# A change to a kernel

A Trainium2 kernel in raw Bass for eight cores. Each change is traced through the code before it is run; then its result is given, and at the end why.

## The inputs

The reference program's inputs, by name, type and shape, before any split over the cores:

~~~text
x: float32 [32, 256, 256]
cond_1024: float32 [32, 256]
L0_cond_router_w: float32 [8, 256]
L0_cond_router_t_w: float32 [8, 256]
L0_cond_router_bias: float32 [8]
L0_cond_sw1: float32 [512, 256]
L0_cond_sw3: float32 [512, 256]
L0_cond_sw2: float32 [256, 512]
L0_cond_rw1: float32 [8, 128, 256]
L0_cond_rw2: float32 [8, 256, 128]
L1_cond_Wx: float32 [256, 256]
L1_cond_Wh: float32 [256, 256]
L1_cond_b: float32 [256]
~~~

## The kernel

This version passes the check below. Parts that the changes do not touch are left out, as marked.

~~~python
from contextlib import ExitStack
import concourse.bass as bass
from concourse import mybir
F32 = mybir.dt.float32
F32R = mybir.dt.float32r
F16 = mybir.dt.float16
ALU = mybir.AluOpType
ACT = mybir.ActivationFunctionType
AX = mybir.AxisListType
P = 128
CORES = 8
BATCH, TIME, DIM = 32, 256, 256
SEQS = BATCH // CORES
EXPERTS = 8
HIDDEN_SHARED = 512
KT = DIM // P
STEPS = 64
CHUNKS = TIME // STEPS
TOK = STEPS * SEQS
SHARED = HIDDEN_SHARED // P
BLOCKS = SHARED + EXPERTS
TILES = 2 * SHARED + EXPERTS
EPS = 1e-9
Z_SCALE = 2.0 ** 8
COND = 0
RW = COND + KT * SEQS
RT = RW + KT * EXPERTS
RB = RT + KT * EXPERTS
RANK = RB + EXPERTS
EYE = RANK + EXPERTS
WH = EYE + P
S_COLS = WH + KT * DIM
TILES_OF = TOK // P
FIRST_TILES, ALL_TILES = TILES_OF, CHUNKS * TILES_OF
LATER_TILES = ALL_TILES - FIRST_TILES
LOGIT_OPS, GATE_OPS, ROUTER_OPS = 1, 23, 24
UP_BANKS = 3
UNITS = ("T0 T1 T2 T3 T4 T5 D0 T6 T7 D1 T8 D2 T9 D3 T10 T11 D4 T12 D5 T13 D6 T14 D7 T15 "
         "D8 D9 D10 D11").split()
UNIT_COLS = KT * P
UNIT_MMS = 6
CHUNK_MMS = len(UNITS) * UNIT_MMS
LOADS = [u.split() for u in ("T0", "T1", "T2 T3", "T4 T5", "T6 T7", "D0 D1", "T8 T9", "D2 D3", "T10 T11", "T12 T13",
                             "T14 T15", "D4 D5", "D6 D7", "D8 D9", "D10 D11")]
PLACES = [u for piece in LOADS for u in piece]
WX = len(PLACES) * UNIT_COLS
W_COLS = WX + KT * DIM
# ... lines 48 to 50 left out
PIECES = list(zip(_ends, _ends[1:])) + [(WX, W_COLS)]
X_AFTER = 4
def place(unit):
    return PLACES.index(unit) * UNIT_COLS
FIRST_SPLITS = [(place(f"T{i}"), place(f"T{i}") + 2 * UNIT_COLS) for i in (2, 4, 6, 8, 10, 12, 14, 0)]
LATER_SPLITS = ([(place(f"D{b}"), place(f"D{b}") + UNIT_COLS) for b in range(BLOCKS)]
                + [(WX + k * DIM, WX + (k + 1) * DIM) for k in range(KT)])
SPLITS = FIRST_SPLITS + LATER_SPLITS
FIRST_X = 2
WHOLE_T = 2
GROUP = 16
GROUPS = STEPS // GROUP
ADD_SLOT = 3
LOW_ROW = 32
BIAS_MMS = KT
INPUT_MMS = BIAS_MMS * 3 * KT
INPUT_LAG = 3
AHEAD, BEHIND = 2, 4
WARM_UPS = 10
def plan():
    blocks = [[], [-2] * AHEAD + [-1] * BEHIND] + [[] for _ in range(2, CHUNKS)]
    inputs = [[] for _ in range(CHUNKS)]
    idle = []
    c = 1
    for t in range(TIME - 1):
        free = RATE + (t < MORE_STEPS)
        for n in range(1, CHUNKS):
            whole, lagged = len(blocks[n]) == CHUNK_MMS, blocks[n] and blocks[n][-1] + INPUT_LAG <= t
            if whole and len(inputs[n]) < (BIAS_MMS + INPUT_MMS if lagged else BIAS_MMS):
                inputs[n] += [t] * INPUT_RATE
                free -= INPUT_RATE
        for _ in range(free):
            if len(blocks[c]) == CHUNK_MMS and c + 1 < CHUNKS:
                c += 1
            (blocks[c] if len(blocks[c]) < CHUNK_MMS else idle).append(t)
    assert all(inputs[n][-1] <= n * STEPS - 3 for n in range(1, CHUNKS))
    return blocks, inputs, idle
RATE, INPUT_RATE = 3, 2
MORE_STEPS = 8
BLOCK_STEPS, INPUT_STEPS, IDLE_STEPS = plan()
# ... lines 91 to 93 left out
    for mm, t in enumerate(BLOCK_STEPS[c]):
# ... lines 95 to 122 left out
PE_WORK, ACT_WORK, DVE_WORK = zip(*([{}] * 3 if c == 0 else work_tables(c) for c in range(CHUNKS)))
# ... lines 124 to 129 left out
    for what, by in wants:
# ... lines 131 to 135 left out
        t += 1
    return act, dve
FIRST_PE = (
    "T0 T1 time_bias logits0 T2 T3 T4 T5 logits1 logits2 logits3 D0 T6 T7 D1 T8 D2 T9 T10 D3 T11 T12 "
    "turn_gates0 turn_gates1 T13 spread0 T14 spread1 T15 spread2 spread3 D4 D5 D6 D7 start D8 D9 D10 D11 inputs"
).split()
FIRST_ACT = (
    "x0 split0 squash0 split1 squash1 squash2 x1 split2 split3 split4 scores split5 squash3 split6 split7 "
    "squash4 squash5 bias squash6 wh squash7 wx squash8 squash9 squash10 squash11"
).split()
FIRST_DVE = (
    "low_x0 low0 half_silu0 low1 product0 cond pick time_bias half_silu1 product1 half_silu2 low_x1 product2 "
    "low2 low3 low4 route0 route1 route2 low5 route3 route4 route5 route6 route7 half_silu3 route8 route9 route10 "
    "product3 route11 route12 route13 low6 route14 route15 route16 route17 route18 route19 route20 route21 "
    "route22 route23 split_gates low7 copy_gates bias wh product4 product5 product6 product7 product8 product9 "
    "product10 product11 residual0 residual1"
).split()
def parted(step):
    what = step.rstrip("0123456789")
    return what, int(step[len(what):] or 0)
ACT_LATER, DVE_LATER = later_tables()
def moe_rnn(nc, x_in, w_in, s_in, b_in, scratch, out):
    with ExitStack() as ctx:
        def sb(name, shape, dt=F32):
            return ctx.enter_context(nc.sbuf_tensor(name, shape, dt))
        def pb(name, shape):
            return ctx.enter_context(nc.psum_tensor(name, shape, F32))
        def sem(name):
            return ctx.enter_context(nc.semaphore(name))
        probe = sb("probe", [P, 1])
        w_raw = sb("w_raw", [P, W_COLS])
        w_hi = sb("w_hi", [P, W_COLS], F32R)
        w_lo = sb("w_lo", [P, W_COLS], F32R)
        small = sb("small", [P, S_COLS])
# ... lines 170 to 172 left out
        x1 = [sb(f"x1_{p}", [P, KT, TOK]) for p in range(2)]
# ... lines 174 to 177 left out
        hs_first = sb("hs_first", [P, BLOCKS, TOK])
# ... lines 179 to 190 left out
        t_bias = sb("t_bias", [P, EXPERTS])
        comb_t = sb("comb_t", [LATER_TILES * EXPERTS, P])
        per_token = {n: sb(n, [P, CHUNKS * TOK // P, EXPERTS])
                     for n in ("logit", "score", "sel", "hit", "first", "mask", "comb")}
        per_tile = {n: sb(n, [P, CHUNKS * TOK // P]) for n in ("top", "den", "inv", "half")}
        gate_twice = sb("gate_twice", [P, TOK // P, LOW_ROW + EXPERTS])
        gate_parts = sb("gate_parts", [LOW_ROW + EXPERTS, TOK], F32R)
        pick = sb("pick", [LOW_ROW + EXPERTS, EXPERTS], F32R)
        rec = [pb(f"rec{p}", [P, 512]) for p in range(2)]
        spare = [pb(f"spare{i}", [P, 512]) for i in range(2)]
        up = [pb(f"up{i}", [P, 512]) for i in range(UP_BANKS)]
        acc = pb("acc", [P, KT, TOK])
        turned, bias_bank = spare[1], rec[0]
        first_gates, later_gates = rec[0], rec[1]
        h = [bank_[:, :].rearrange("p (m n) -> p m n", m=KT) for bank_ in (spare[1], spare[0])]
        spread = [bank_[:, n * TOK:(n + 1) * TOK] for bank_ in (rec[0], *spare, rec[1])
                  for n in range(2)]
        probe_set = sem("probe_set")
        small_loaded = sem("small_loaded")
        wh_loaded = sem("wh_loaded")
        b_loaded = sem("b_loaded")
        x_loaded = [sem(f"x_loaded{c}") for c in range(CHUNKS)]
        w_loaded = [sem(f"w_loaded{i}") for i in range(len(PIECES))]
        comb_stored = sem("comb_stored")
        picks_made = sem("picks_made")
        picks_cleared = sem("picks_cleared")
        gate_twice_cleared = sem("gate_twice_cleared")
# ... lines 218 to 227 left out
        t_bias_done = sem("t_bias_done")
        t_bias_copied = sem("t_bias_copied")
        logits_done = sem("logits_done")
        score_done = sem("score_done")
        router_step = sem("router_step")
        comb_turned = [sem(f"comb_turned{i}") for i in range(2)]
        comb_copied = sem("comb_copied")
        up_done = sem("up_done")
        act_done = sem("act_done")
        u_done = sem("u_done")
        hs_done = sem("hs_done")
        hs_hi_done = sem("hs_hi_done")
        hs_lo_done = sem("hs_lo_done")
        block_done = sem("block_done")
# ... lines 242 to 268 left out
        def high_part(t):
            return state_parts[(t - 1) % 4][:, :, SEQS:2 * SEQS]
        def low_part(t):
            return state_parts[t % 4][:, :, 0:SEQS]
        def up_bank(c, tile):
            return up[(c * TILES + tile) % UP_BANKS][:, 0:TOK]
        def piece_of(col):
            return next(i for i, (a, b) in enumerate(PIECES) if a <= col < b)
        def splits_to(col):
            return next(i for i, (a, b) in enumerate(SPLITS) if a <= col < b) + 1
        def x_parts_to(c, k):
            return c + 1 if c < FIRST_X else FIRST_X + (c - FIRST_X) * KT + k + 1
        @block.sync
        def _(sp):
            def load_x(c):
                sp.dma_start(x[:, c], x_in[c]).then_inc(x_loaded[c], 16)
            load_x(0)
            for n, (a, b) in enumerate(PIECES):
                sp.dma_start(w_raw[:, a:b], w_in[a * P:b * P].rearrange("(p n) -> p n", p=P)).then_inc(w_loaded[n], 16)
                if n + 1 == X_AFTER:
                    for c in range(1, CHUNKS):
                        load_x(c)
            sp.dma_start(small[:, WH:], s_in[:, WH:]).then_inc(wh_loaded, 16)
            sp.wait_ge(b_cleared, 2)
            for row in (0, LOW_ROW):
                sp.dma_start(b_raw[row:row + 1, :], b_in).then_inc(b_loaded, 16)
            def gates_out():
                sp.wait_ge(comb_copied, 1)
                sp.dma_start(scratch[:, :], comb_t[:, :]).then_inc(comb_stored, 16)
                sp.wait_ge(comb_stored, 16)
            def gates_in(c):
                rows = scratch[(c - 1) * 2 * EXPERTS:c * 2 * EXPERTS, :].rearrange("(o r) n -> o (r n)", o=1)
# ... lines 301 to 319 left out
            store(CHUNKS - 1, slice(0, KT), slice(late, TOK))
            sp.wait_ge(out_stored, 16 * (KT * CHUNKS + 1))
        @block.tensor
        def _(pe):
            def mm(dst, w, v, start=False, stop=False):
                return pe.matmul(dst, w, v, start=start, stop=stop, skip_group_check=True)
            def time_bias():
                pe.wait_ge(cond_tiled, 1)
                for k in range(KT):
                    ins = mm(bias_bank[:, 0:EXPERTS], cond_t[:, k, :],
                             small[:, RT + k * EXPERTS:RT + (k + 1) * EXPERTS], k == 0, k == KT - 1)
                ins.then_inc(t_bias_done, 1)
            def logits(c):
                if c == 0:
                    pe.wait_ge(small_loaded, 16)
                pe.wait_ge(x_loaded[c], 16)
                for i in range(TILES_OF):
                    n = c * TILES_OF + i
                    for k in range(KT):
                        ins = mm(turned[:, n * EXPERTS:(n + 1) * EXPERTS], x[:, c, k, i * P:(i + 1) * P],
                                 small[:, RW + k * EXPERTS:RW + (k + 1) * EXPERTS], n == 0 and k == 0)
                ins.then_inc(logits_done, 1)
            def turn_first_gates():
                pe.wait_ge(t_bias_copied, 1)
                pe.wait_ge(router_step, GATE_OPS)
                for n in range(FIRST_TILES):
                    ins = pe.transpose(first_gates[0:LOW_ROW + EXPERTS, n * P:(n + 1) * P], gate_twice[:, n, :],
                                       small[:, EYE:EYE + P])
                ins.then_inc(comb_turned[0], 1)
            def turn_later_gates():
                pe.wait_ge(router_step, ROUTER_OPS)
                pe.transpose(later_gates[0:LATER_TILES * EXPERTS, 0:P],
                             per_token["comb"][:, FIRST_TILES:, :].rearrange("p t e -> p (t e)"),
                             small[:, EYE:EYE + P]).then_inc(comb_turned[1], 1)
            def spread_gates(n):
                if n == 0:
                    pe.wait_ge(picks_made, 2)
                    pe.wait_ge(gate_lo_done, 1)
                if n == 3:
                    pe.wait_ge(comb_copied, 1)
                for e in (2 * n, 2 * n + 1):
                    rows = pick[:, e:e + 1].broadcast_to([LOW_ROW + EXPERTS, P])
                    ins = mm(spread[e], rows, gate_parts[:, :], e % 2 == 0, True)
                ins.then_inc(gate_spread, 1)
            def high_ready(col):
                pe.wait_ge(w_hi_done, splits_to(col))
            def low_ready(col):
                pe.wait_ge(w_lo_done, splits_to(col))
            def up_wait(c, i):
                back, prev = divmod(c * TILES + i - UP_BANKS, TILES)
                if back >= 0:
                    if prev >= 2 * SHARED:
                        pe.wait_ge(act_done, back * BLOCKS + prev - SHARED + 1)
                    elif prev % 2:
                        pe.wait_ge(hs_done, back * BLOCKS + prev // 2 + 1)
                    else:
                        pe.wait_ge(u_done, back * SHARED + prev // 2 + 1)
            def up_whole(i):
                up_wait(0, i)
                col = place(f"T{i}")
                pe.wait_ge(w_loaded[piece_of(col)], 16)
                if i == 0:
                    pe.wait_ge(x_loaded[0], 16)
                for k in range(KT):
                    ins = mm(up_bank(0, i), w_raw[:, col + k * P:col + (k + 1) * P], x[:, 0, k, :], k == 0, k == KT - 1)
                ins.then_inc(up_done, 1)
            def up_mm(c, i, n):
                part, k = divmod(n, KT)
                if n == 0:
                    up_wait(c, i)
                col = place(f"T{i}") + k * P
                if i == (WHOLE_T if c == 0 else 0):
                    if part == 0 and (k == 0 or c >= FIRST_X):
                        pe.wait_ge(x_hi_done, x_parts_to(c, k))
                    if part == 1 and (k == 0 or c >= FIRST_X):
                        pe.wait_ge(x_lo_done, x_parts_to(c, k))
                if (c == 0 or c == 1 and i < WHOLE_T) and k == 0:
                    if part == 0:
                        high_ready(col)
                    if part == 2:
                        low_ready(col)
                w = w_lo if part == 2 else w_hi
                v = x_lo if part == 1 else x_hi
                ins = mm(up_bank(c, i), w[:, col:col + P], v[:, c, k, :], n == 0, n == UNIT_MMS - 1)
                if n == UNIT_MMS - 1:
                    ins.then_inc(up_done, 1)
            def down_whole(b):
                pe.wait_ge(hs_done, b + 1)
                col = place(f"D{b}")
                pe.wait_ge(w_loaded[piece_of(col)], 16)
                for m in range(KT):
                    ins = mm(acc[:, m, :], w_raw[:, col + m * P:col + (m + 1) * P], hs_first[:, b, :],
                             b == 0 and m == 0, b == BLOCKS - 1)
                ins.then_inc(block_done, 1)
            def down_mm(c, b, n):
                part, m = divmod(n, KT)
                col = place(f"D{b}") + m * P
                if n == 0:
                    pe.wait_ge(hs_hi_done, (c - 1) * BLOCKS + b + 1)
                    if b == 0:
                        pe.wait_ge(x1_done, c * KT)
                if c == 1 and part == 0 and m == 0:
                    high_ready(col)
                if c == 1 and part == 1 and m == 0:
                    low_ready(col)
                if part == 2 and m == 0:
                    pe.wait_ge(hs_lo_done, (c - 1) * BLOCKS + b + 1)
                w = w_lo if part == 1 else w_hi
                v = hs_lo[b % 6] if part == 2 else hs_hi[b % 6]
                ins = mm(acc[:, m, :], w[:, col:col + P], v[:, :], b == 0 and n == 0, b == BLOCKS - 1 and part == 2)
                if n == UNIT_MMS - 1:
                    ins.then_inc(block_done, 1)
            def bias_mm(c, m):
                if c == 0 and m == 0:
                    pe.wait_ge(ones_set, 1)
                    pe.wait_ge(b_lo_done, 1)
                    pe.wait_ge(hs_done, SHARED + 2)
                mm(rec[c % 2][:, m * TOK:(m + 1) * TOK], b_parts[:, m * P:(m + 1) * P], ones[:, :], m == 0)
            def input_whole(k):
                if k == 0:
                    pe.wait_ge(wx_scaled, 1)
                pe.wait_ge(x1_done, k + 1)
                for m in range(KT):
                    col = WX + k * DIM + m * P
                    ins = mm(rec[0][:, m * TOK:(m + 1) * TOK], w_raw[:, col:col + P], x1[0][:, k, :])
                if k == KT - 1:
                    ins.then_inc(input_done, 1)
# ... lines 447 to 509 left out
            for what, n in map(parted, FIRST_PE):
                if what == "time_bias":
                    time_bias()
                if what == "logits":
                    logits(n)
                if what == "turn_gates" and n == 0:
                    turn_first_gates()
                if what == "turn_gates" and n == 1:
                    turn_later_gates()
                if what == "spread":
                    spread_gates(n)
                if what == "T" and n < WHOLE_T:
                    up_whole(n)
                elif what == "T":
                    for mm_ in range(UNIT_MMS):
                        up_mm(0, n, mm_)
                if what == "D":
                    down_whole(n)
                if what == "start":
                    for mm_ in range(BIAS_MMS):
                        bias_mm(0, mm_)
# ... lines 531 to 547 left out
        def _(act):
            def split(n):
                a, b = SPLITS[n]
                if a < WX:
                    for i in range(piece_of(a), piece_of(b - 1) + 1):
                        act.wait_ge(w_loaded[i], 16)
                else:
                    act.wait_ge(wx_scaled, 1)
                act.copy(w_hi[:, a:b], w_raw[:, a:b]).then_inc(w_hi_done, 1)
            def scale_wx():
                act.wait_ge(w_loaded[len(PIECES) - 1], 16)
                act.activation(w_raw[:, WX:W_COLS], w_raw[:, WX:W_COLS], ACT.Copy, scale=Z_SCALE
                               ).then_inc(wx_scaled, 1)
            def split_wh():
                act.wait_ge(wh_loaded, 16)
                act.activation(wh_hi[:, :], small[:, WH:WH + KT * DIM], ACT.Copy, scale=Z_SCALE).then_inc(wh_hi_done, 1)
            def split_x(c):
                act.wait_ge(x_loaded[c], 16)
                act.copy(x_hi[:, c], x[:, c]).then_inc(x_hi_done, 1)
            def part_x(n):
                c, k = FIRST_X + n // KT, n % KT
                act.wait_ge(x_loaded[c], 16)
                act.copy(x_hi[:, c, k], x[:, c, k]).then_inc(x_hi_done, 1)
            def split_bias():
                act.wait_ge(b_cleared, 2)
                act.wait_ge(b_loaded, 32)
                act.activation(b_parts[0:LOW_ROW + 1, :], b_raw[:, :], ACT.Copy, scale=Z_SCALE).then_inc(b_hi_done, 1)
            def scores():
                act.wait_ge(router_step, LOGIT_OPS)
                act.activation(per_token["score"][:, :, :], per_token["logit"][:, :, :], ACT.Sigmoid
                               ).then_inc(score_done, 1)
            def squash(c, b):
                tile = 2 * b if b < SHARED else b + SHARED
                act.wait_ge(up_done, c * TILES + tile + 1)
                if c > 0:
                    act.wait_ge(hs_done, (c - 1) * BLOCKS + b + 1)
                if b < SHARED:
                    ins = act.activation(g[b][:, :], up_bank(c, tile), ACT.Tanh, scale=0.5)
                else:
                    ins = act.activation(g[b][:, :], up_bank(c, tile), ACT.Gelu)
                ins.then_inc(act_done, 1)
            def high(c, b):
                act.wait_ge(hs_done, c * BLOCKS + b + 1)
                if (c - 1) * BLOCKS + b >= 6:
                    act.wait_ge(block_done, c * BLOCKS + b - 5)
                act.copy(hs_hi[b % 6][:, :], hs[b % 4][:, :]).then_inc(hs_hi_done, 1)
            def high_x1(c, k):
# ... lines 595 to 623 left out
            for what, n in map(parted, FIRST_ACT):
# ... lines 625 to 632 left out
                if what == "bias":
                    split_bias()
                if what == "scores":
                    scores()
                if what == "squash":
                    squash(0, n)
            act.wait_ge(input_done, 1)
# ... lines 640 to 651 left out
        def _(pool):
            pool.memset(probe[:, :], 0.0).then_inc(probe_set, 1)
            pool.memset(ones[:, :].bitcast(F32), 1.0).then_inc(ones_set, 1)
            pool.memset(b_parts[:, :].bitcast(F32), 0.0).then_inc(b_cleared, 1)
            pool.memset(b_raw[:, :], 0.0).then_inc(b_cleared, 1)
            pool.memset(pick[:, :].bitcast(F32), 0.0).then_inc(picks_cleared, 1)
            pool.memset(gate_twice[:, :, :], 0.0).then_inc(gate_twice_cleared, 1)
            pool.wait_ge(small_loaded, 16)
            pool.tensor_copy(cond_t[:, :, :].rearrange("p k (t b) -> p k t b", b=SEQS),
                             small[:, COND:COND + KT * SEQS].rearrange("p (k o b) -> p k o b", k=KT, o=1)
                             .broadcast_to([P, KT, P // SEQS, SEQS])).then_inc(cond_tiled, 1)
        @block.vector
        def _(dve):
            def low_split(n):
                a, b = SPLITS[n]
                dve.wait_ge(w_hi_done, n + 1)
                dve.tensor_tensor(w_lo[:, a:b], w_raw[:, a:b], w_hi[:, a:b].bitcast(F32), ALU.subtract
                                  ).then_inc(w_lo_done, 1)
# ... lines 670 to 674 left out
            def low_wh():
                dve.wait_ge(wh_hi_done, 1)
                dve.scalar_tensor_tensor(out=wh_lo[:, :], in0=small[:, WH:WH + KT * DIM], scalar=Z_SCALE,
                                         in1=wh_hi[:, :], op0=ALU.mult, op1=ALU.subtract).then_inc(wh_lo_done, 1)
            def low_x(c):
                dve.wait_ge(x_hi_done, c + 1)
                dve.tensor_tensor(x_lo[:, c], x[:, c], x_hi[:, c].bitcast(F32), ALU.subtract).then_inc(x_lo_done, 1)
            def each(v):
                p, n = v.shape
                return v.rearrange("p (t o) -> p t o", o=1).broadcast_to([p, n, EXPERTS])
            def per_expert(v, tiles):
                return v.rearrange("p (o e) -> p o e", o=1).broadcast_to([P, tiles, EXPERTS])
            def routing(op):
                v, first = per_token, slice(0, FIRST_TILES)
                top, den, inv, half = (per_tile[n][:, :] for n in ("top", "den", "inv", "half"))
                bias, rank, t_bias_all = (per_expert(a, ALL_TILES) for a in (
                    small[:, RB:RB + EXPERTS], small[:, RANK:RANK + EXPERTS], t_bias[:, :]))
                logit, score, sel, hit, mask1, mask, comb = (
                    v[n][:, :, :] for n in ("logit", "score", "sel", "hit", "first", "mask", "comb"))
                if op == 0:
                    dve.wait_ge(logits_done, CHUNKS)
                elif op == LOGIT_OPS:
                    dve.wait_ge(score_done, 1)
                else:
                    dve.wait_ge(router_step, op)
                if op == 0:
                    raw = turned[:, 0:ALL_TILES * EXPERTS].rearrange("p (t e) -> p t e", t=ALL_TILES)
                    ins = dve.tensor_tensor(logit, raw, t_bias_all, ALU.add)
                elif op == 1:
                    ins = dve.tensor_tensor(sel, score, bias, ALU.add)
                elif op in (2, 8):
                    ins = dve.tensor_reduce(top, sel, AX.X, ALU.max)
                elif op in (3, 9):
                    ins = dve.tensor_tensor(hit, sel, each(top), ALU.is_equal)
                elif op in (4, 10):
                    ins = dve.tensor_tensor(hit, hit, rank, ALU.mult)
                elif op in (5, 11):
                    ins = dve.tensor_reduce(top, hit, AX.X, ALU.max)
                elif op in (6, 12):
                    ins = dve.tensor_tensor(mask1 if op == 6 else mask, hit, each(top), ALU.is_equal)
                elif op == 7:
                    ins = dve.scalar_tensor_tensor(out=sel, in0=mask1, scalar=-3.0e38, in1=sel, op0=ALU.mult,
                                                   op1=ALU.add)
                elif op == 13:
                    ins = dve.tensor_tensor(mask, mask1, mask, ALU.add)
                elif op == 14:
                    ins = dve.tensor_tensor(comb, mask, score, ALU.mult)
                elif op == 15:
                    ins = dve.tensor_reduce(den, comb, AX.X, ALU.add)
                elif op == 16:
                    ins = dve.tensor_scalar(inv, den, EPS, None, ALU.add)
                elif op == 17:
                    ins = dve.tensor_scalar(half, den, EPS, 0.5, ALU.is_le, ALU.mult)
                elif op == 18:
                    ins = dve.reciprocal(inv, inv)
                elif op == 19:
                    ins = dve.tensor_tensor(mask, mask, each(half), ALU.mult)
                elif op == 20:
                    ins = dve.tensor_tensor(comb, comb, each(inv), ALU.mult)
                elif op in (21, 22):
                    if op == 21:
                        dve.wait_ge(gate_twice_cleared, 1)
                    col = 0 if op == 21 else LOW_ROW
                    ins = dve.tensor_tensor(gate_twice[:, :, col:col + EXPERTS], v["comb"][:, first, :],
                                            v["mask"][:, first, :], ALU.max)
                else:
                    later = slice(FIRST_TILES, ALL_TILES)
                    ins = dve.tensor_tensor(v["comb"][:, later, :], v["comb"][:, later, :], v["mask"][:, later, :], ALU.max)
                ins.then_inc(router_step, 1)
            def split_gates():
                dve.wait_ge(comb_turned[0], 1)
                dve.tensor_copy(gate_parts[:, :], first_gates[0:LOW_ROW + EXPERTS, 0:TOK]).then_inc(gate_hi_done, 1)
                dve.wait_ge(gate_hi_done, 1)
                low = slice(LOW_ROW, LOW_ROW + EXPERTS)
                dve.tensor_tensor(gate_parts[low, :], first_gates[low, 0:TOK], gate_parts[low, :].bitcast(F32),
                                  ALU.subtract).then_inc(gate_lo_done, 1)
            def copy_gates():
                dve.wait_ge(comb_turned[1], 1)
                dve.tensor_copy(comb_t[:, :], later_gates[0:LATER_TILES * EXPERTS, 0:P]).then_inc(comb_copied, 1)
            def make_picks():
                dve.wait_ge(small_loaded, 16)
# ... lines 756 to 778 left out
            def product(c, b):
# ... lines 780 to 787 left out
                else:
# ... lines 789 to 791 left out
                    elif e == 0:
                        dve.wait_ge(gate_loaded[c], 16)
                    dve.wait_ge(act_done, c * BLOCKS + b + 1)
                    halves = [v.rearrange("p (s n) -> p s n", s=2) for v in (into, g[b][:, :])]
                    gates = spread[e].rearrange("p (s n) -> p s n", s=2) if c == 0 else gate_bc[c % 2][:, :, e, :]
                    dve.tensor_tensor(halves[0], halves[1], gates, ALU.mult).then_inc(hs_done, 1)
            def low(c, b):
                dve.wait_ge(hs_hi_done, (c - 1) * BLOCKS + b + 1)
                if (c - 1) * BLOCKS + b >= 6:
                    dve.wait_ge(block_done, c * BLOCKS + b - 5)
                dve.tensor_tensor(hs_lo[b % 6][:, :], hs[b % 4][:, :], hs_hi[b % 6][:, :].bitcast(F32), ALU.subtract
                                  ).then_inc(hs_lo_done, 1)
            def residual(c, m):
                if m == 0:
                    dve.wait_ge(block_done, (c + 1) * BLOCKS)
                    if c >= 2:
                        dve.wait_ge(out_stored, 16 * KT * (c - 1))
                dve.scalar_tensor_tensor(out=x1[c % 2][:, m, :], in0=acc[:, m, :], scalar=1.0 / 3.0, in1=x[:, c, m, :],
                                         op0=ALU.mult, op1=ALU.add).then_inc(x1_done, 1)
            def low_x1(c, k):
                dve.wait_ge(x1_hi_done, (c - 1) * KT + k + 1)
                if c > 1:
                    dve.wait_ge(input_done, c)
                dve.tensor_tensor(x1_lo[:, k, :], x1[c % 2][:, k, :], x1_hi[:, k, :].bitcast(F32), ALU.subtract
                                  ).then_inc(x1_lo_done, 1)
# ... lines 817 to 842 left out
            for what, n in map(parted, FIRST_DVE):
# ... lines 844 to 854 left out
                    low_x(n)
                if what == "low":
                    low_split(n)
                if what == "route":
                    routing(n)
                if what == "split_gates":
                    split_gates()
                if what == "copy_gates":
# ... lines 863 to 879 left out
def kernel(x, cond_1024, L0_cond_router_w, L0_cond_router_t_w, L0_cond_router_bias, L0_cond_sw1,
# ... lines 881 to 884 left out
    def rows(a):
        a = np.asarray(a).reshape(KT, P, -1)
        return a.transpose(1, 0, 2).reshape(P, -1)
    def cols(a):
        return rows(np.asarray(a).T)
    x_np = np.asarray(x).reshape(CORES, SEQS, CHUNKS, STEPS, KT, P).transpose(0, 2, 5, 4, 3, 1)
    x_np = np.ascontiguousarray(x_np).reshape(CORES, CHUNKS, P, KT, TOK)
    w1, w3, wx = cols(L0_cond_sw1), cols(L0_cond_sw3), rows(L1_cond_Wx)
    sw2, rw1, rw2 = np.asarray(L0_cond_sw2), np.asarray(L0_cond_rw1), np.asarray(L0_cond_rw2)
    def unit(name):
        i = int(name[1:])
        if name[0] == "T" and i < 2 * SHARED:
            return (w3 if i % 2 else w1).reshape(P, KT, SHARED, P)[:, :, i // 2].reshape(P, UNIT_COLS)
        if name[0] == "T":
            return rw1[i - 2 * SHARED].reshape(P, KT, P).transpose(2, 1, 0).reshape(P, UNIT_COLS)
        if i < SHARED:
            return sw2[:, i * P:(i + 1) * P].T
        return rw2[i - SHARED].T
    w_np = np.concatenate([np.concatenate([unit(name) for name in piece], axis=1).reshape(-1) for piece in LOADS]
                          + [wx.reshape(-1)])
    bias = np.broadcast_to(np.asarray(L0_cond_router_bias)[None, :], (P, EXPERTS))
    rank = np.broadcast_to(np.arange(EXPERTS, 0, -1, dtype=np.float32)[None, :], (P, EXPERTS))
    eye = np.eye(P, dtype=np.float32)
    b_np = np.asarray(L1_cond_b).reshape(1, DIM)
    maps = []
    for n in range(CORES):
        cond = np.asarray(cond_1024)[n * SEQS:(n + 1) * SEQS]
        s_np = np.concatenate([cols(cond), cols(L0_cond_router_w), cols(L0_cond_router_t_w), bias, rank, eye,
                               rows(L1_cond_Wh)], axis=1)
        maps.append({"x_in": x_np[n], "w_in": w_np, "s_in": np.ascontiguousarray(s_np), "b_in": b_np})
    nc = bacc.Bacc("TRN2", target_bir_lowering=False, num_devices=CORES)
    ins = [nc.dram_tensor(n, a.shape, F32, kind="ExternalInput").ap() for n, a in maps[0].items()]
    scratch = nc.dram_tensor("scratch", (LATER_TILES * EXPERTS, P), F32, kind="Internal").ap()
    out = nc.dram_tensor("out", (P, CHUNKS, KT, TOK), F32, kind="ExternalOutput").ap()
# ... lines 919 to 924 left out
~~~

## The check

Each version is built for the chip and then run in the instruction-level simulator with its race detector on. The run must end, and the outputs must be finite and agree with the reference within bounds. A version can fail by a data race, a semaphore race, a deadlock, NaN or inf, wrong values, a read of memory that it has not written, or a refusal by the build. The simulator fills memory that was never written with NaN and refuses most reads of bytes that still belong to an earlier tile.

## Change 1, to the kernel above

~~~diff
--- before.py
+++ after.py
@@ -31,9 +31,10 @@
 WH = EYE + P
 S_COLS = WH + KT * DIM
 TILES_OF = TOK // P
-FIRST_TILES, ALL_TILES = TILES_OF, CHUNKS * TILES_OF
-LATER_TILES = ALL_TILES - FIRST_TILES
-LOGIT_OPS, GATE_OPS, ROUTER_OPS = 1, 23, 24
+ALL_TILES = CHUNKS * TILES_OF
+ROUTE_TILES = [(0, TILES_OF), (TILES_OF, ALL_TILES)]
+LATER_TILES = ALL_TILES - TILES_OF
+LOGIT_OPS, ROUTER_OPS = 1, [22, 21]
 UP_BANKS = 3
 UNITS = ("T0 T1 T2 T3 T4 T5 D0 T6 T7 D1 T8 D2 T9 D3 T10 T11 D4 T12 D5 T13 D6 T14 D7 T15 "
          "D8 D9 D10 D11").split()
@@ -52,12 +53,12 @@
 X_AFTER = 4
 def place(unit):
     return PLACES.index(unit) * UNIT_COLS
-FIRST_SPLITS = [(place(f"T{i}"), place(f"T{i}") + 2 * UNIT_COLS) for i in (2, 4, 6, 8, 10, 12, 14, 0)]
+FIRST_SPLITS = [(place(f"T{i}"), place(f"T{i}") + 2 * UNIT_COLS) for i in (4, 6, 8, 10, 12, 14, 0, 2)]
 LATER_SPLITS = ([(place(f"D{b}"), place(f"D{b}") + UNIT_COLS) for b in range(BLOCKS)]
                 + [(WX + k * DIM, WX + (k + 1) * DIM) for k in range(KT)])
 SPLITS = FIRST_SPLITS + LATER_SPLITS
 FIRST_X = 2
-WHOLE_T = 2
+WHOLE_T = 4
 GROUP = 16
 GROUPS = STEPS // GROUP
 ADD_SLOT = 3
@@ -66,7 +67,7 @@
 INPUT_MMS = BIAS_MMS * 3 * KT
 INPUT_LAG = 3
 AHEAD, BEHIND = 2, 4
-WARM_UPS = 10
+WARM_UPS = 8
 def plan():
     blocks = [[], [-2] * AHEAD + [-1] * BEHIND] + [[] for _ in range(2, CHUNKS)]
     inputs = [[] for _ in range(CHUNKS)]
@@ -136,19 +137,23 @@
         t += 1
     return act, dve
 FIRST_PE = (
-    "T0 T1 time_bias logits0 T2 T3 T4 T5 logits1 logits2 logits3 D0 T6 T7 D1 T8 D2 T9 T10 D3 T11 T12 "
-    "turn_gates0 turn_gates1 T13 spread0 T14 spread1 T15 spread2 spread3 D4 D5 D6 D7 start D8 D9 D10 D11 inputs"
+    "T0 T1 time_bias logits0 T2 T3 T4 logits1 T5 D0 logits2 D1 T6 logits3 T7 T8 D2 turn_gates0 T9 T10 spread0 "
+    "spread1 spread2 D3 T11 T12 spread3 T13 T14 T15 left4 left5 left6 left7 start left8 left9 left10 left11 "
+    "turn_gates1 right4 right5 right6 right7 right8 right9 right10 right11 inputs"
 ).split()
 FIRST_ACT = (
-    "x0 split0 squash0 split1 squash1 squash2 x1 split2 split3 split4 scores split5 squash3 split6 split7 "
-    "squash4 squash5 bias squash6 wh squash7 wx squash8 squash9 squash10 squash11"
+    "x0 squash0 scores0 split0 squash1 x1 squash2 split1 split2 squash3 split3 scores1 split4 squash4 split5 "
+    "squash5 split6 split7 squash6 bias squash7 wh squash8 wx squash9 squash10 squash11"
 ).split()
 FIRST_DVE = (
-    "low_x0 low0 half_silu0 low1 product0 cond pick time_bias half_silu1 product1 half_silu2 low_x1 product2 "
-    "low2 low3 low4 route0 route1 route2 low5 route3 route4 route5 route6 route7 half_silu3 route8 route9 route10 "
-    "product3 route11 route12 route13 low6 route14 route15 route16 route17 route18 route19 route20 route21 "
-    "route22 route23 split_gates low7 copy_gates bias wh product4 product5 product6 product7 product8 product9 "
-    "product10 product11 residual0 residual1"
+    "cond pick low_x0 half_silu0 product0 time_bias first_route0 first_route1 first_route2 first_route3 low0 "
+    "first_route4 first_route5 half_silu1 first_route6 first_route7 product1 first_route8 first_route9 low_x1 "
+    "half_silu2 first_route10 first_route11 product2 first_route12 first_route13 first_route14 first_route15 low1 "
+    "first_route16 first_route17 first_route18 first_route19 first_route20 first_route21 low2 half_silu3 low3 later_route0 product3 low4 "
+    "later_route1 later_route2 later_route3 split_gates low5 later_route4 later_route5 later_route6 product4 "
+    "product5 low6 product6 later_route7 later_route8 product7 low7 later_route9 later_route10 product8 bias "
+    "later_route11 later_route12 product9 wh later_route13 later_route14 product10 later_route15 later_route16 "
+    "product11 later_route17 later_route18 later_route19 later_route20 copy_gates residual0 residual1"
 ).split()
 def parted(step):
     what = step.rstrip("0123456789")
@@ -192,7 +197,7 @@
         comb_t = sb("comb_t", [LATER_TILES * EXPERTS, P])
         per_token = {n: sb(n, [P, CHUNKS * TOK // P, EXPERTS])
                      for n in ("logit", "score", "sel", "hit", "first", "mask", "comb")}
-        per_tile = {n: sb(n, [P, CHUNKS * TOK // P]) for n in ("top", "den", "inv", "half")}
+        per_tile = {n: sb(n, [P, CHUNKS * TOK // P]) for n in ("top", "den")}
         gate_twice = sb("gate_twice", [P, TOK // P, LOW_ROW + EXPERTS])
         gate_parts = sb("gate_parts", [LOW_ROW + EXPERTS, TOK], F32R)
         pick = sb("pick", [LOW_ROW + EXPERTS, EXPERTS], F32R)
@@ -201,15 +206,17 @@
         up = [pb(f"up{i}", [P, 512]) for i in range(UP_BANKS)]
         acc = pb("acc", [P, KT, TOK])
         turned, bias_bank = spare[1], rec[0]
-        first_gates, later_gates = rec[0], rec[1]
+        first_gates, later_gates = rec[0], spare[0]
+        first_sums = [acc[:, 0, :], rec[1][:, 0:TOK]]
         h = [bank_[:, :].rearrange("p (m n) -> p m n", m=KT) for bank_ in (spare[1], spare[0])]
-        spread = [bank_[:, n * TOK:(n + 1) * TOK] for bank_ in (rec[0], *spare, rec[1])
+        spread = [bank_[:, n * TOK:(n + 1) * TOK] for bank_ in (rec[0], *spare, rec[0])
                   for n in range(2)]
         probe_set = sem("probe_set")
         small_loaded = sem("small_loaded")
         wh_loaded = sem("wh_loaded")
         b_loaded = sem("b_loaded")
-        x_loaded = [sem(f"x_loaded{c}") for c in range(CHUNKS)]
+        first_x_loaded = [sem(f"first_x_loaded{k}") for k in range(KT)]
+        x_loaded = {c: sem(f"x_loaded{c}") for c in range(1, CHUNKS)}
         w_loaded = [sem(f"w_loaded{i}") for i in range(len(PIECES))]
         comb_stored = sem("comb_stored")
         picks_made = sem("picks_made")
@@ -229,7 +236,8 @@
         t_bias_copied = sem("t_bias_copied")
         logits_done = sem("logits_done")
         score_done = sem("score_done")
-        router_step = sem("router_step")
+        router_step = [sem(f"router_step{i}") for i in range(2)]
+        left_done = sem("left_done")
         comb_turned = [sem(f"comb_turned{i}") for i in range(2)]
         comb_copied = sem("comb_copied")
         up_done = sem("up_done")
@@ -281,10 +289,16 @@
         @block.sync
         def _(sp):
             def load_x(c):
-                sp.dma_start(x[:, c], x_in[c]).then_inc(x_loaded[c], 16)
-            load_x(0)
-            for n, (a, b) in enumerate(PIECES):
+                sp.dma_start(x[:, c], x_in[c].rearrange("(p k n) -> p k n", k=KT, n=TOK)).then_inc(x_loaded[c], 16)
+            def load_w(n):
+                a, b = PIECES[n]
                 sp.dma_start(w_raw[:, a:b], w_in[a * P:b * P].rearrange("(p n) -> p n", p=P)).then_inc(w_loaded[n], 16)
+            for k in range(KT):
+                sp.dma_start(x[:, 0, k], x_in[0].rearrange("(k p n) -> k p n", k=KT, n=TOK)[k]
+                             ).then_inc(first_x_loaded[k], 16)
+                load_w(k)
+            for n in range(KT, len(PIECES)):
+                load_w(n)
                 if n + 1 == X_AFTER:
                     for c in range(1, CHUNKS):
                         load_x(c)
@@ -332,31 +346,35 @@
             def logits(c):
                 if c == 0:
                     pe.wait_ge(small_loaded, 16)
-                pe.wait_ge(x_loaded[c], 16)
+                if c > 0:
+                    pe.wait_ge(x_loaded[c], 16)
                 for i in range(TILES_OF):
                     n = c * TILES_OF + i
                     for k in range(KT):
                         ins = mm(turned[:, n * EXPERTS:(n + 1) * EXPERTS], x[:, c, k, i * P:(i + 1) * P],
                                  small[:, RW + k * EXPERTS:RW + (k + 1) * EXPERTS], n == 0 and k == 0)
                 ins.then_inc(logits_done, 1)
-            def turn_first_gates():
-                pe.wait_ge(t_bias_copied, 1)
-                pe.wait_ge(router_step, GATE_OPS)
-                for n in range(FIRST_TILES):
-                    ins = pe.transpose(first_gates[0:LOW_ROW + EXPERTS, n * P:(n + 1) * P], gate_twice[:, n, :],
+            def turn_gates(i):
+                pe.wait_ge(router_step[i], ROUTER_OPS[i])
+                if i == 0:
+                    pe.wait_ge(t_bias_copied, 1)
+                    for n in range(TILES_OF):
+                        ins = pe.transpose(first_gates[0:LOW_ROW + EXPERTS, n * P:(n + 1) * P], gate_twice[:, n, :],
+                                           small[:, EYE:EYE + P])
+                else:
+                    pe.wait_ge(hs_done, SHARED + 4)
+                    ins = pe.transpose(later_gates[0:LATER_TILES * EXPERTS, 0:P],
+                                       per_token["comb"][:, TILES_OF:, :].rearrange("p t e -> p (t e)"),
                                        small[:, EYE:EYE + P])
-                ins.then_inc(comb_turned[0], 1)
-            def turn_later_gates():
-                pe.wait_ge(router_step, ROUTER_OPS)
-                pe.transpose(later_gates[0:LATER_TILES * EXPERTS, 0:P],
-                             per_token["comb"][:, FIRST_TILES:, :].rearrange("p t e -> p (t e)"),
-                             small[:, EYE:EYE + P]).then_inc(comb_turned[1], 1)
+                ins.then_inc(comb_turned[i], 1)
             def spread_gates(n):
                 if n == 0:
                     pe.wait_ge(picks_made, 2)
                     pe.wait_ge(gate_lo_done, 1)
+                if n == 2:
+                    pe.wait_ge(router_step[1], LOGIT_OPS)
                 if n == 3:
-                    pe.wait_ge(comb_copied, 1)
+                    pe.wait_ge(hs_done, SHARED + 2)
                 for e in (2 * n, 2 * n + 1):
                     rows = pick[:, e:e + 1].broadcast_to([LOW_ROW + EXPERTS, P])
                     ins = mm(spread[e], rows, gate_parts[:, :], e % 2 == 0, True)
@@ -378,9 +396,9 @@
                 up_wait(0, i)
                 col = place(f"T{i}")
                 pe.wait_ge(w_loaded[piece_of(col)], 16)
-                if i == 0:
-                    pe.wait_ge(x_loaded[0], 16)
                 for k in range(KT):
+                    if i == 0:
+                        pe.wait_ge(first_x_loaded[k], 16)
                     ins = mm(up_bank(0, i), w_raw[:, col + k * P:col + (k + 1) * P], x[:, 0, k, :], k == 0, k == KT - 1)
                 ins.then_inc(up_done, 1)
             def up_mm(c, i, n):
@@ -403,14 +421,17 @@
                 ins = mm(up_bank(c, i), w[:, col:col + P], v[:, c, k, :], n == 0, n == UNIT_MMS - 1)
                 if n == UNIT_MMS - 1:
                     ins.then_inc(up_done, 1)
-            def down_whole(b):
+            def down_whole(b, halves):
                 pe.wait_ge(hs_done, b + 1)
                 col = place(f"D{b}")
                 pe.wait_ge(w_loaded[piece_of(col)], 16)
-                for m in range(KT):
-                    ins = mm(acc[:, m, :], w_raw[:, col + m * P:col + (m + 1) * P], hs_first[:, b, :],
-                             b == 0 and m == 0, b == BLOCKS - 1)
-                ins.then_inc(block_done, 1)
+                for m in halves:
+                    ins = mm(first_sums[m], w_raw[:, col + m * P:col + (m + 1) * P], hs_first[:, b, :],
+                             b == 0, b == BLOCKS - 1)
+                    if m == 0 and b == BLOCKS - 1:
+                        ins.then_inc(left_done, 1)
+                    if m == KT - 1:
+                        ins.then_inc(block_done, 1)
             def down_mm(c, b, n):
                 part, m = divmod(n, KT)
                 col = place(f"D{b}") + m * P
@@ -433,7 +454,7 @@
                 if c == 0 and m == 0:
                     pe.wait_ge(ones_set, 1)
                     pe.wait_ge(b_lo_done, 1)
-                    pe.wait_ge(hs_done, SHARED + 2)
+                    pe.wait_ge(hs_done, BLOCKS)
                 mm(rec[c % 2][:, m * TOK:(m + 1) * TOK], b_parts[:, m * P:(m + 1) * P], ones[:, :], m == 0)
             def input_whole(k):
                 if k == 0:
@@ -512,10 +533,8 @@
                     time_bias()
                 if what == "logits":
                     logits(n)
-                if what == "turn_gates" and n == 0:
-                    turn_first_gates()
-                if what == "turn_gates" and n == 1:
-                    turn_later_gates()
+                if what == "turn_gates":
+                    turn_gates(n)
                 if what == "spread":
                     spread_gates(n)
                 if what == "T" and n < WHOLE_T:
@@ -524,7 +543,11 @@
                     for mm_ in range(UNIT_MMS):
                         up_mm(0, n, mm_)
                 if what == "D":
-                    down_whole(n)
+                    down_whole(n, range(KT))
+                if what == "left":
+                    down_whole(n, [0])
+                if what == "right":
+                    down_whole(n, [1])
                 if what == "start":
                     for mm_ in range(BIAS_MMS):
                         bias_mm(0, mm_)
@@ -562,7 +585,8 @@
                 act.wait_ge(wh_loaded, 16)
                 act.activation(wh_hi[:, :], small[:, WH:WH + KT * DIM], ACT.Copy, scale=Z_SCALE).then_inc(wh_hi_done, 1)
             def split_x(c):
-                act.wait_ge(x_loaded[c], 16)
+                for loaded in (first_x_loaded if c == 0 else [x_loaded[c]]):
+                    act.wait_ge(loaded, 16)
                 act.copy(x_hi[:, c], x[:, c]).then_inc(x_hi_done, 1)
             def part_x(n):
                 c, k = FIRST_X + n // KT, n % KT
@@ -572,9 +596,10 @@
                 act.wait_ge(b_cleared, 2)
                 act.wait_ge(b_loaded, 32)
                 act.activation(b_parts[0:LOW_ROW + 1, :], b_raw[:, :], ACT.Copy, scale=Z_SCALE).then_inc(b_hi_done, 1)
-            def scores():
-                act.wait_ge(router_step, LOGIT_OPS)
-                act.activation(per_token["score"][:, :, :], per_token["logit"][:, :, :], ACT.Sigmoid
+            def scores(i):
+                a, b = ROUTE_TILES[i]
+                act.wait_ge(router_step[i], LOGIT_OPS)
+                act.activation(per_token["score"][:, a:b, :], per_token["logit"][:, a:b, :], ACT.Sigmoid
                                ).then_inc(score_done, 1)
             def squash(c, b):
                 tile = 2 * b if b < SHARED else b + SHARED
@@ -633,7 +658,7 @@
                 if what == "bias":
                     split_bias()
                 if what == "scores":
-                    scores()
+                    scores(n)
                 if what == "squash":
                     squash(0, n)
             act.wait_ge(input_done, 1)
@@ -684,21 +709,23 @@
                 return v.rearrange("p (t o) -> p t o", o=1).broadcast_to([p, n, EXPERTS])
             def per_expert(v, tiles):
                 return v.rearrange("p (o e) -> p o e", o=1).broadcast_to([P, tiles, EXPERTS])
-            def routing(op):
-                v, first = per_token, slice(0, FIRST_TILES)
-                top, den, inv, half = (per_tile[n][:, :] for n in ("top", "den", "inv", "half"))
-                bias, rank, t_bias_all = (per_expert(a, ALL_TILES) for a in (
+            def routing(i, op):
+                a, b = ROUTE_TILES[i]
+                n, done = b - a, router_step[i]
+                logit, score, sel, hit, mask1, mask, comb = (
+                    per_token[k][:, a:b, :] for k in ("logit", "score", "sel", "hit", "first", "mask", "comb"))
+                top, den = (per_tile[k][:, a:b] for k in ("top", "den"))
+                bias, rank, t_bias_all = (per_expert(v, n) for v in (
                     small[:, RB:RB + EXPERTS], small[:, RANK:RANK + EXPERTS], t_bias[:, :]))
-                logit, score, sel, hit, mask1, mask, comb = (
-                    v[n][:, :, :] for n in ("logit", "score", "sel", "hit", "first", "mask", "comb"))
                 if op == 0:
-                    dve.wait_ge(logits_done, CHUNKS)
+                    dve.wait_ge(logits_done, (1, CHUNKS)[i])
+                    dve.wait_ge(t_bias_copied, 1)
                 elif op == LOGIT_OPS:
-                    dve.wait_ge(score_done, 1)
+                    dve.wait_ge(score_done, i + 1)
                 else:
-                    dve.wait_ge(router_step, op)
+                    dve.wait_ge(done, op)
                 if op == 0:
-                    raw = turned[:, 0:ALL_TILES * EXPERTS].rearrange("p (t e) -> p t e", t=ALL_TILES)
+                    raw = turned[:, a * EXPERTS:b * EXPERTS].rearrange("p (t e) -> p t e", t=n)
                     ins = dve.tensor_tensor(logit, raw, t_bias_all, ALU.add)
                 elif op == 1:
                     ins = dve.tensor_tensor(sel, score, bias, ALU.add)
@@ -722,25 +749,23 @@
                 elif op == 15:
                     ins = dve.tensor_reduce(den, comb, AX.X, ALU.add)
                 elif op == 16:
-                    ins = dve.tensor_scalar(inv, den, EPS, None, ALU.add)
+                    ins = dve.scalar_tensor_tensor(out=mask, in0=each(den), scalar=EPS, in1=mask, op0=ALU.is_le,
+                                                   op1=ALU.mult)
                 elif op == 17:
-                    ins = dve.tensor_scalar(half, den, EPS, 0.5, ALU.is_le, ALU.mult)
+                    ins = dve.tensor_scalar(den, den, EPS, None, ALU.add)
                 elif op == 18:
-                    ins = dve.reciprocal(inv, inv)
+                    ins = dve.reciprocal(den, den)
                 elif op == 19:
-                    ins = dve.tensor_tensor(mask, mask, each(half), ALU.mult)
-                elif op == 20:
-                    ins = dve.tensor_tensor(comb, comb, each(inv), ALU.mult)
-                elif op in (21, 22):
-                    if op == 21:
-                        dve.wait_ge(gate_twice_cleared, 1)
-                    col = 0 if op == 21 else LOW_ROW
-                    ins = dve.tensor_tensor(gate_twice[:, :, col:col + EXPERTS], v["comb"][:, first, :],
-                                            v["mask"][:, first, :], ALU.max)
+                    ins = dve.tensor_tensor(comb, comb, each(den), ALU.mult)
                 else:
-                    later = slice(FIRST_TILES, ALL_TILES)
-                    ins = dve.tensor_tensor(v["comb"][:, later, :], v["comb"][:, later, :], v["mask"][:, later, :], ALU.max)
-                ins.then_inc(router_step, 1)
+                    out = comb
+                    if i == 0:
+                        if op == 20:
+                            dve.wait_ge(gate_twice_cleared, 1)
+                        col = 0 if op == 20 else LOW_ROW
+                        out = gate_twice[:, :, col:col + EXPERTS]
+                    ins = dve.scalar_tensor_tensor(out=out, in0=mask, scalar=0.5, in1=comb, op0=ALU.mult, op1=ALU.max)
+                ins.then_inc(done, 1)
             def split_gates():
                 dve.wait_ge(comb_turned[0], 1)
                 dve.tensor_copy(gate_parts[:, :], first_gates[0:LOW_ROW + EXPERTS, 0:TOK]).then_inc(gate_hi_done, 1)
@@ -802,11 +827,14 @@
                 dve.tensor_tensor(hs_lo[b % 6][:, :], hs[b % 4][:, :], hs_hi[b % 6][:, :].bitcast(F32), ALU.subtract
                                   ).then_inc(hs_lo_done, 1)
             def residual(c, m):
-                if m == 0:
+                if c == 0 and m == 0:
+                    dve.wait_ge(left_done, 1)
+                elif c == 0 or m == 0:
                     dve.wait_ge(block_done, (c + 1) * BLOCKS)
                     if c >= 2:
                         dve.wait_ge(out_stored, 16 * KT * (c - 1))
-                dve.scalar_tensor_tensor(out=x1[c % 2][:, m, :], in0=acc[:, m, :], scalar=1.0 / 3.0, in1=x[:, c, m, :],
+                dve.scalar_tensor_tensor(out=x1[c % 2][:, m, :], in0=first_sums[m] if c == 0 else acc[:, m, :],
+                                         scalar=1.0 / 3.0, in1=x[:, c, m, :],
                                          op0=ALU.mult, op1=ALU.add).then_inc(x1_done, 1)
             def low_x1(c, k):
                 dve.wait_ge(x1_hi_done, (c - 1) * KT + k + 1)
@@ -855,8 +883,8 @@
                     low_x(n)
                 if what == "low":
                     low_split(n)
-                if what == "route":
-                    routing(n)
+                if what in ("first_route", "later_route"):
+                    routing(0 if what == "first_route" else 1, n)
                 if what == "split_gates":
                     split_gates()
                 if what == "copy_gates":
@@ -888,7 +916,9 @@
     def cols(a):
         return rows(np.asarray(a).T)
     x_np = np.asarray(x).reshape(CORES, SEQS, CHUNKS, STEPS, KT, P).transpose(0, 2, 5, 4, 3, 1)
-    x_np = np.ascontiguousarray(x_np).reshape(CORES, CHUNKS, P, KT, TOK)
+    x_np = x_np.reshape(CORES, CHUNKS, P, KT, TOK)
+    x_np = np.stack([(x_np[:, c].transpose(0, 2, 1, 3) if c == 0 else x_np[:, c]).reshape(CORES, -1)
+                     for c in range(CHUNKS)], axis=1)
     w1, w3, wx = cols(L0_cond_sw1), cols(L0_cond_sw3), rows(L1_cond_Wx)
     sw2, rw1, rw2 = np.asarray(L0_cond_sw2), np.asarray(L0_cond_rw1), np.asarray(L0_cond_rw2)
     def unit(name):
@@ -911,7 +941,7 @@
         cond = np.asarray(cond_1024)[n * SEQS:(n + 1) * SEQS]
         s_np = np.concatenate([cols(cond), cols(L0_cond_router_w), cols(L0_cond_router_t_w), bias, rank, eye,
                                rows(L1_cond_Wh)], axis=1)
-        maps.append({"x_in": x_np[n], "w_in": w_np, "s_in": np.ascontiguousarray(s_np), "b_in": b_np})
+        maps.append({"x_in": np.ascontiguousarray(x_np[n]), "w_in": w_np, "s_in": np.ascontiguousarray(s_np), "b_in": b_np})
     nc = bacc.Bacc("TRN2", target_bir_lowering=False, num_devices=CORES)
     ins = [nc.dram_tensor(n, a.shape, F32, kind="ExternalInput").ap() for n, a in maps[0].items()]
     scratch = nc.dram_tensor("scratch", (LATER_TILES * EXPERTS, P), F32, kind="Internal").ap()
~~~

### Trace

1. The hunks in order.
- Constants: ROUTE_TILES = [(0,2),(2,8)], LATER_TILES = 6, ROUTER_OPS = [22, 21].
- FIRST_SPLITS starts at T4, with T0 and T2 last. WHOLE_T goes from 2 to 4, WARM_UPS from 10 to 8.
- FIRST_PE, FIRST_ACT and FIRST_DVE are reordered. Routing runs in two passes, and down blocks 4..11 are split into left and right.
- `inv` and `half` are dropped.
- Banks: `later_gates` moves to spare[0]; `first_sums` is acc[:,0] and rec[1][:,0:256]; spread e6, e7 move to rec[0].
- Semaphores: first_x_loaded[2], x_loaded as a dict for 1..3, router_step[2], left_done.
- SP loads chunk 0 by k; the host x layout is flattened per chunk.
- Logits, turn_gates, spread_gates, up_whole, down_whole, bias_mm, split_x, scores, routing and residual are rewritten to match.

2. x layout. The host array is (core, chunk, p, k, tok); chunk 0 becomes (k, p, tok) and is flattened, the others stay (p, k, tok). The device reads `"(k p n) -> k p n"` for chunk 0 and `"(p k n) -> p k n"` for the rest. Both match, with 128·2·256 = 65536 elements per chunk. `load_w(0)` and `load_w(1)` sit between the k loads, then n = 2 onward, so n+1 == 4 still triggers the later x loads.

3. Who waits for chunk 0? T0 waits `first_x_loaded[k]` for each k before its matmul. `logits0` and T1..T3 follow on the same PE queue, so both halves are covered. `split_x(0)` waits both semaphores, and low_x0 waits x_hi_done. part_x uses only c >= 2, which is in the dict.

4. Splits. T4 gives splits_to = 1, T6 2, T8 3, T10 4, T12 5, T14 6, T0 7, T2 8. ACT issues split0..7 and DVE low0..7 in that order, so counts and indices agree. In chunk 1, `c == 1 and i < WHOLE_T` makes T0..T3 wait 7 and 8; the larger tiles were waited for in chunk 0. D and Wx splits keep indices 8 and up. The x parts wait fires at T4, the first split tile.

5. Does first_route0 read bank spare[1] while PE writes logits1 there? It waits only `logits_done` >= 1. On PE, logits1 follows T4, and T4's part 2 waits `w_lo_done` >= 1, which is low0. DVE places low0 after first_route3, and first_route2 waits router_step[0] >= 2, reached only after op 0 completed. So the read ends before logits1 starts. later_route0 waits logits_done 4, and the next writer, spread2, waits `router_step[1]` >= 1. This bank is ordered. The single start at n == 0 leaves the other columns' bits clear, and nothing else writes spare[1] in between, so logits1..3 overwrite and then add, as the Trainium skill's PSUM page describes.

6. Bank rec[0]. time_bias writes it; turn_gates0 waits t_bias_copied. split_gates reads; spread0 waits gate_lo_done. Products 4 and 5 read e0, e1; spread3 rewrites the bank after hs_done >= 6, exactly products 0..5. Products 10, 11 read e6, e7; `start` waits hs_done >= 12 before the bias goes in. Each reuse has a wait.

7. Bank spare[0]. spread1 puts e2, e3 there, read by products 6 and 7. turn_gates1 waits hs_done >= 8, which is products 0..7, before transposing into it. copy_gates reads after comb_turned[1]. Could a state step's h overwrite it too early? copy_gates precedes residual0 on DVE, whose queue is strict FIFO by the skill, and input_whole waits x1_done; the state code itself is left out.

8. Bank rec[1]. D0 starts both `first_sums` banks with start at b == 0, one accumulation per bank. D0..D3 do both halves, left4..11 only acc, right4..11 only rec[1]. block_done rises in D0..D3 (4) and right4..11 (8), 12 in all, as residual1 and the chunk 1 counts require. left_done rises once, at left11. residual0 reads acc while right writes rec[1], a different bank; residual1 waits block_done 12. inputs write rec[0] meanwhile.

Is rec[1] reused too soon by bias_mm(1, m)? plan() admits inputs[1] only when blocks[1] is whole, so after down_mm(1, 0), which waits x1_done >= 2. That includes residual1. The acc restart at chunk 1 has the same wait.

9. Routing ops. Op 16 gives mask = (den <= EPS)·mask, op 17 adds EPS, op 18 inverts, op 19 scales comb, op 20 takes max(0.5·mask, comb). The old half was 0.5·(den <= EPS), so the values agree. The first pass uses ops 20 and 21 for the two column groups of gate_twice, 22 increments. The later pass ends at op 20 in comb, 21 increments. Each op waits its predecessor's count. Pass slices a:b are disjoint. Operands are SBUF tensors starting at partition 0, except op 0, which has one PSUM input; that is legal for DVE.

10. score_done serves both passes. scores1 waits router_step[1] >= 1, which DVE reaches only after first_route1 has consumed count 1. No ambiguous wait.

11. Progress, first trips. T3 needs u_done 1 (half_silu0), T4 hs_done 1 and low0. low0 needs split0, after scores0, after first_route0, after t_bias: PE gave that before T2. T5 needs u_done 2 (squash1 on T2). D1 and T6 need hs_done 2; T6 also low1, behind product2, which needs T4 and T5 only. T6 is then free.

12. Progress, middle. T8 needs low2, after first_route21. turn_gates0 needs 22. T9 needs half_silu3 (T6), T10 product3 and low3; product3 sits behind later_route0, which needs logits3, before T7 on PE. scores1 needs only later_route0 and split3, so low4 and later_route1 proceed. split_gates needs comb_turned[0], issued before T9. spread0..2 follow, the last needing later_route0, already past.

13. Progress, end. low5 needs split5, after squash4 on T8. T11 and T12 need act_done 5 and 6. product5 needs T9, product6 T10, so spread3 at hs_done 6 passes. T13 needs act_done 7, T14 8 and low5, T15 9. product10 needs spread3 and T14, product11 T15. `start` needs product11 and low_bias, which is before product9 on DVE. left8..11 and turn_gates1 (21 later ops, none needing left) follow; residual0 and residual1 then have their counts. No cycle appears.

14. Left out: product's gate_spread wait, make_picks, scale_condition, copy_time_bias, the state functions and the warm-up bank. scale_condition moves to the head of DVE; its waits are not printed.

15. Weighing. No fault was met. The riskiest new access is first_route0 reading spare[1] before logits1, closed by T4's `low_ready` wait on low0, issued behind router_step[0] >= 2. Next is rec[1] as a sum bank, closed by `pe.wait_ge(x1_done, c * KT)`. The forecast is a pass, with residual risk in the unprinted functions.

Verdict before the run: it passes the check (chance of passing: 83 in 100).

### Result

The version passed the check. It also gave the right result on a Trainium2 chip.

## Why change 1 passed

A near version failed with a data race:

~~~text
RaceCondition: Single-core race (core 0)
READ(t_bias) without proper synchronization with prior op WRITE(t_bias) which is DVE instruction #7, but this READ is only synchronized with DVE instructions through #5.
Prior Instruction I-5005 : DVE TensorCopy wait:S[t_bias_done]>=1 out=[dt.float32@t_bias_set:[[8, 128], [1, 8]]] in=[dt.float32@rec0_set:[[512, 128], [1, 8]]]  update:S[t_bias_copied]++1
Current Instruction I-5007 : DVE TensorTensor wait:S[logits_done]>=1 out=[dt.float32@logit_set:[[64, 128], [1, 16]]] in=[dt.float32@spare1_set:[[512, 128], [1, 16]], dt.float32@t_bias_set:[[8, 128], [0, 2], [1, 8]]] op=AluOpType.add  update:S[router_step0]++1
~~~

From that version to this one:

~~~diff
--- before.py
+++ after.py
@@ -216,5 +216,6 @@
         wh_loaded = sem("wh_loaded")
         b_loaded = sem("b_loaded")
-        x_loaded = [sem(f"x_loaded{c}") for c in range(CHUNKS)]
+        first_x_loaded = [sem(f"first_x_loaded{k}") for k in range(KT)]
+        x_loaded = {c: sem(f"x_loaded{c}") for c in range(1, CHUNKS)}
         w_loaded = [sem(f"w_loaded{i}") for i in range(len(PIECES))]
         comb_stored = sem("comb_stored")
@@ -294,5 +295,6 @@
                 sp.dma_start(w_raw[:, a:b], w_in[a * P:b * P].rearrange("(p n) -> p n", p=P)).then_inc(w_loaded[n], 16)
             for k in range(KT):
-                sp.dma_start(x[:, 0, k], x_in[0].rearrange("(k p n) -> k p n", k=KT, n=TOK)[k]).then_inc(x_loaded[0], 16)
+                sp.dma_start(x[:, 0, k], x_in[0].rearrange("(k p n) -> k p n", k=KT, n=TOK)[k]
+                             ).then_inc(first_x_loaded[k], 16)
                 load_w(k)
             for n in range(KT, len(PIECES)):
@@ -397,5 +399,5 @@
                 for k in range(KT):
                     if i == 0:
-                        pe.wait_ge(x_loaded[0], 16 * (k + 1))
+                        pe.wait_ge(first_x_loaded[k], 16)
                     ins = mm(up_bank(0, i), w_raw[:, col + k * P:col + (k + 1) * P], x[:, 0, k, :], k == 0, k == KT - 1)
                 ins.then_inc(up_done, 1)
@@ -584,5 +586,6 @@
                 act.activation(wh_hi[:, :], small[:, WH:WH + KT * DIM], ACT.Copy, scale=Z_SCALE).then_inc(wh_hi_done, 1)
             def split_x(c):
-                act.wait_ge(x_loaded[c], 16 * KT if c == 0 else 16)
+                for loaded in (first_x_loaded if c == 0 else [x_loaded[c]]):
+                    act.wait_ge(loaded, 16)
                 act.copy(x_hi[:, c], x[:, c]).then_inc(x_hi_done, 1)
             def part_x(n):
@@ -717,4 +720,5 @@
                 if op == 0:
                     dve.wait_ge(logits_done, (1, CHUNKS)[i])
+                    dve.wait_ge(t_bias_copied, 1)
                 elif op == LOGIT_OPS:
                     dve.wait_ge(score_done, i + 1)
~~~

The place where the near version broke is op 0 of the first routing pass. Previously it waited `logits_done` at `CHUNKS`. logits1 followed T5, and T5 waits `u_done` 2, likely raised by half_silu1 (its body is left out), which followed time_bias on DVE. If so, that wait also covered the copy into `t_bias`.

Now the first pass waits `logits_done` 1. logits0 stands before T2 and waits for no `t_bias` copy, and FIRST_DVE puts first_route0 directly after time_bias. What keeps it right is `dve.wait_ge(t_bias_copied, 1)`.

The near version lacks that line. Its message names the pair: I-5005, the TensorCopy that writes `t_bias` and raises `t_bias_copied`, and I-5007, the TensorTensor that reads it and waits only `logits_done` >= 1. The detector finds the read synchronized only through DVE instruction #5, while the write is #7.

The other lines that differ are a separate change, which this message does not concern. In the near version two DMAs each raise `x_loaded[0]` by 16, so a wait for 16 does not by itself show that the first half has landed; `first_x_loaded` gives each DMA its own semaphore. Those lines add no wait between the two DVE instructions named above.

The deciding rule comes from the message, and the Trainium skill's VectorE page agrees: order on the one queue does not make a read after a write safe without a semaphore. No run of the near version on a chip is shown.

The trace in hindsight. The forecast was right, but the deciding wait was not examined. Step 5 is false: first_route0 "waits only `logits_done` >= 1"; op 0 also has `dve.wait_ge(t_bias_copied, 1)`, the very line the near version lacks. Step 9 is false: "Each op waits its predecessor's count"; op 1 waits `score_done` at i + 1 and op 0 has no predecessor. Step 15 accordingly ranked the bank `spare[1]` as riskiest and left the `t_bias` read out. Recounted and sound: the block_done total of 12, the 22 and 21 routing increments, and the `hs_done` thresholds 6, 8 and 12. Step 2 is loose on one point: `load_w(1)` comes after the second k load, not between the two. Step 11 rests partly on half_silu, left out, and step 14 lists other hidden functions; the pass settles those doubts for this run.

To carry over. When a change lowers a wait's threshold so that an operation runs earlier, check every operand the old threshold covered indirectly, including one written just before on the same VectorE queue, for a wait or an explicit drain that still covers it.
